# A change to a kernel

A Trainium2 kernel in raw Bass. Each change is traced through the code before it is run; then its result is given, and at the end why.

## The inputs

The reference program's inputs, by name, type and shape:

~~~text
L0_attn_hidden_states: float32 [8, 512, 128]
L0_attn_Wq: float32 [128, 128]
L0_attn_Wk: float32 [128, 128]
L0_attn_Wv: float32 [128, 128]
L0_attn_Wg: float32 [128, 128]
L0_attn_Wo: float32 [128, 128]
L0_attn_lepe_w: float32 [128, 1, 5]
L0_attn_lepe_b: float32 [128]
L0_ffn_shared_gate: float32 [256, 128]
L0_ffn_shared_up: float32 [256, 128]
L0_ffn_shared_down: float32 [128, 256]
L0_ffn_gate_w: float32 [8, 128, 256]
L0_ffn_up_w: float32 [8, 128, 256]
L0_ffn_down_w: float32 [8, 256, 128]
L0_ffn_router_w: float32 [8, 128]
L0_ffn_routing_bias: float32 [8]
~~~

## The kernel

This version passes the check below. Parts that the changes do not touch are left out, as marked.

~~~python
from contextlib import ExitStack
import numpy as np
import concourse.bass as bass
from concourse import mybir
P = 128
ALU = mybir.AluOpType
ACT = mybir.ActivationFunctionType
AX = mybir.AxisListType
F32 = mybir.dt.float32
F32R = mybir.dt.float32r
BF16 = mybir.dt.bfloat16
I32 = mybir.dt.int32
B, S, D = 8, 512, 128
T = S // P
NH, DK = 8, 16
E = 8
I = 256
HALVES = I // P
GU = 2 * I
EW = 2 * GU + I
TAPS = 5
PAD = TAPS // 2
VW = D + 2
EPS = 1e-5
LN_LINKS = 3
ROUTE_LINKS = 15
PLACE_LINKS = 8
PER_DMA = 0.4
STARTS = (-2.6, -2.2, 3.0, 4.0, 11.0, 13.0, 22.0, 24.0)
NA = 5
GROUPS = {1: ((0, 2), (2, 4), (4, 6), (6, 8)), 3: ((0, 2), (2, 4), (4, 6), (6, 8))}
NG = {l: len(GROUPS[l]) for l in (1, 3)}
XT, XB, HB, YB, GB = 4, 6, 4, 3, 2
YG = 3
def blocks(l, g):
    first, end = GROUPS[l][g]
    return 2 * T * (end - first) + E - 1
def pairs(l, g):
    return (blocks(l, g) + 1) // 2
def group_of(l, b):
    return next(g for g, (first, end) in enumerate(GROUPS[l]) if first <= b < end)
class Plan:
    def __init__(self):
        self.units, self.stage, self.load_at = [], {}, {}
        self.special, self.ready, self.pool = [], {}, 0.0
        st = self.stage
        for b, t in enumerate(STARTS):
            st["ln", 1, b], st["root", 1, b], st["shift", 1, b], st["norm", 1, b] = t, t + 0.2, t + 0.4, t + 0.5
# ... lines 49 to 75 left out
    def router(self, l, b, t):
        st = self.stage
        st["logits", l, b], st["bias", l, b] = t, t + 0.2
        g = group_of(l, b)
        if b + 1 == GROUPS[l][g][1]:
            st["clamp", l, g], st["sigmoid", l, g] = t + 0.3, t + 0.4
            st["probs", l, g], st["rank", l, g] = t + 0.6, t + 0.9
            self.scatter(l, g, t + 1.3)
    def scatter(self, l, g, t):
        st = self.stage
        st["count", l, g], st["place", l, g], st["table", l, g], st["weigh", l, g] = t, t + 0.2, t + 0.5, t + 0.8
        self.pool = max(t + 0.6, self.pool)
        for n in range(2 * T * (GROUPS[l][g][1] - GROUPS[l][g][0])):
            st["scatter", l, g, n] = self.pool
            self.pool += PER_DMA
        self.ready[l, g] = self.pool + 0.5
    def gather(self, l, g, t):
        st = self.stage
        self.pool = max(t, self.pool)
        for b in range(*GROUPS[l][g]):
            for n in range(2 * T):
                st["gather", l, b, n] = self.pool
                self.pool += PER_DMA
            st["combine", l, b] = self.pool + 0.8
            st["store", b] = self.pool + 1.5
    def norm(self, l, b, t):
        st = self.stage
        st["ln", l, b], st["root", l, b], st["shift", l, b], st["norm", l, b] = t, t + 0.6, t + 1.0, t + 1.1
        st["turn", l, b], st["hi", l, b], st["lo", l, b] = t + 1.5, t + 1.7, t + 1.9
    def before_attention(self, b, t):
        self.norm(2, b, t)
        self.special.append((t + 2.2, ("A", b, "KV")))
    def attention(self, b, which, k):
# ... lines 109 to 115 left out
        else:
# ... lines 117 to 123 left out
            self.special += [(k + 8, ("S", 3, b, 0)), (k + 8.1, ("S", 3, b, 1))]
    def tenth(self, name, *key):
        return int(round(10 * self.stage[(name, *key)]))
def build(nc, x, wq, wqp, wk, wv, wg, wo, lepe_w, lepe_b, sgate, sup, sdown, gate_w, up_w, down_w,
          router, rbias, cos_f, sin_f, cos_t, sin_t, blockmask, headmask, expand, tri, ident_in, earlier,
          block_rows, rising, out):
    plan = Plan()
    units = plan.units
    slot_of = {u: k for k, u in enumerate(units) if u}
    routed = [u for u in units if u and u[0] == "R"]
    nth_routed = {u: n for n, u in enumerate(routed)}
    hidden_units = [u for u in units if u and u[0] in "RS"]
    nth_hidden = {u: n for n, u in enumerate(hidden_units)}
    shared = [u[1:3] for u in units if u and u[0] == "S" and u[3] == 1]
    nth_shared = {lb: n for n, lb in enumerate(shared)}
    nth_unit = {u: n for n, u in enumerate([u for u in units if u])}
    turns = sorted([(l, b) for l in (1, 2, 3) for b in range(B)], key=lambda lb: plan.stage[("turn", *lb)])
    xt_of = {lb: n % XT for n, lb in enumerate(turns)}
    first_slot = int(np.floor(min(plan.stage.values())))
    end_slot = int(np.ceil(max(plan.stage.values()))) + 3
    def last_reader(l, b):
        return ("A", b, "VG") if l == 2 else ("S", l, b, 1)
    with ExitStack() as ctx:
        def sb(name, shape, dt=F32):
            return ctx.enter_context(nc.sbuf_tensor(name, shape, dt))
        def ps(name, shape=(P, 512)):
            return ctx.enter_context(nc.psum_tensor(name, list(shape), F32))
        def sem(name):
            return ctx.enter_context(nc.semaphore(name))
        gu = [ps(f"gu{i}", (P, 2, 512)) for i in range(2)]
        ht_ps = ps("ht_ps")
        xt_ps = ps("xt_ps")
        m0, m1 = ps("misc0"), ps("misc1")
        w = sb("w", [P, E, EW])
        w_flat = w[:].rearrange("p e n -> p (e n)")
        sw_hi, sw_lo = sb("sw_hi", [P, GU], F32R), sb("sw_lo", [P, GU], F32R)
# ... lines 160 to 164 left out
        QQ, KV, VG = slice(0, 2 * D), slice(2 * D, 4 * D), slice(3 * D, 5 * D)
# ... lines 166 to 176 left out
        NBMAX = max(2 * pairs(l, g) for l in (1, 3) for g in range(NG[l]))
        rows_sb = sb("rows_sb", [P, NBMAX])
        rising_sb = sb("rising_sb", [P, E])
        X = sb("X", [P, B, T, D])
        xn = sb("xn", [P, B, T, D])
# ... lines 182 to 187 left out
        groups = [(l, g) for l in (1, 3) for g in range(NG[l])]
        tiles = {(l, g): T * (GROUPS[l][g][1] - GROUPS[l][g][0]) for l, g in groups}
# ... lines 190 to 192 left out
        places = {lg: sb("places%d_%d" % lg, [P, 2, tiles[lg]], I32) for lg in groups}
        offsets = {lg: sb("offsets%d_%d" % lg, [P, 2 * pairs(*lg)], I32) for lg in groups}
        TMAX = max(tiles.values())
# ... lines 196 to 222 left out
        sorted_rows = [nc.dram_tensor(f"x_sorted{g}", [n, D], F32).ap() for g, n in enumerate(room)]
        x_sorted = {(l, g): sorted_rows[g][0:2 * pairs(l, g) * P] for l, g in groups}
        y_sorted = {lg: nc.dram_tensor("y_sorted%d_%d" % lg, [2 * pairs(*lg) * P, D], F32).ap() for lg in groups}
# ... lines 226 to 246 left out
        xt_hi_done = {l: sem(f"xt_hi_done{l}") for l in (1, 2, 3)}
        xt_lo_done = {l: sem(f"xt_lo_done{l}") for l in (1, 2, 3)}
        logits_ready = {l: sem(f"logits_ready{l}") for l in (1, 3)}
        bias_link = {l: sem(f"bias_link{l}") for l in (1, 3)}
        logits_read = {l: sem(f"logits_read{l}") for l in (1, 3)}
        clamped = {l: sem(f"clamped{l}") for l in (1, 3)}
        sig_done = {l: sem(f"sig_done{l}") for l in (1, 3)}
        route_link = {l: sem(f"route_link{l}") for l in (1, 3)}
        chosen_done = {l: sem(f"chosen_done{l}") for l in (1, 3)}
        weigh_link = {l: sem(f"weigh_link{l}") for l in (1, 3)}
        counts_ready = {l: sem(f"counts_ready{l}") for l in (1, 3)}
        counts_read = {l: sem(f"counts_read{l}") for l in (1, 3)}
        place_link = {l: sem(f"place_link{l}") for l in (1, 3)}
        places_done = {l: sem(f"places_done{l}") for l in (1, 3)}
        offsets_done = {l: sem(f"offsets_done{l}") for l in (1, 3)}
        scattered = {lg: sem("scattered%d_%d" % lg) for lg in groups}
        gathered = [sem(f"gathered{b}") for b in range(B)]
        q_cos_done, q_sin_done, q_rot_done = sem("q_cos_done"), sem("q_sin_done"), sem("q_rot_done")
        k_copied, k_link, k_rot_done = sem("k_copied"), sem("k_link"), sem("k_rot_done")
        vT_done, v_tok_done, og_done = sem("vT_done"), sem("v_tok_done"), sem("og_done")
        kv_ready, kv_bd_done, den_ready, den_link = sem("kv_ready"), sem("kv_bd_done"), sem("den_ready"), sem("den_link")
        rden_done, rdenT_ready, rdenT_done, rbc_ready, rbc_done = (sem(n) for n in (
            "rden_done", "rdenT_ready", "rdenT_done", "rbc_ready", "rbc_done"))
        conv0_done, conv_link, num_ready, att_done = sem("conv0_done"), sem("conv_link"), sem("num_ready"), sem("att_done")
        o_sum_done, oT_done, proj_ready = sem("o_sum_done"), sem("oT_done"), sem("proj_ready")
        stored = sem("stored")
        def wait(eng, s, value):
            if value > 0:
                eng.wait_ge(s, value)
        def update(l, b, step):
            early = plan.tenth("combine", l, b) < 10 * (slot_of["S", l, b, 1] + 2) + 2
            order = (("first", "second", "shared") if early else ("shared", "first", "second"))
            if step == "attention":
                return 4
            return (0 if l == 1 else 4) + order.index(step) + 1
        def freed(k):
            u = units[k]
            if u is None:
                return None
            if u[0] == "R":
                return (y_copied, nth_routed[u] + 1), (h_done, nth_hidden[u] + 1)
            if u[0] == "S":
                return (h_done, nth_hidden[u] + 1), (h_done, nth_hidden[u] + 1)
            b = u[1]
            return {"Q": ((q_cos_done, b + 1), (q_sin_done, b + 1)), "VG": ((vT_done, b + 1), (og_done, b + 1)),
                    "KV": ((v_tok_done, b + 1), (v_tok_done, b + 1))}[u[2]]
        def place(*items):
            at = {}
            for tenth, pieces in sorted(items, key=lambda item: item[0]):
                at.setdefault(tenth, []).extend(pieces if isinstance(pieces, tuple) else (pieces,))
            return at
        def unit_at(k):
            return units[k] if 0 <= k < len(units) else None
        def run(at, fixed):
            for tenth in range(10 * first_slot, 10 * end_slot):
                if tenth % 10 in fixed:
                    fixed[tenth % 10](tenth // 10)
                for piece in at.get(tenth, ()):
                    piece()
        block = ctx.enter_context(nc.Block())
        aw_raw, router_raw = raw_attn[:, 0:NA * D], raw_attn[:, NA * D:]
        @block.sync
        def _(sp):
            def load_x(b):
                sp.dma_start(X[:, b], x[b].rearrange("(t p) d -> p t d", p=P)).then_inc(x_loaded[b], 16)
            def load_pair(u):
                def piece():
                    _, l, g, n = u
                    r = nth_routed[u]
                    if n == 0:
                        sp.wait_ge(scattered[l, g], 16 * 2 * tiles[l, g])
                    wait(sp, xbt_ready, r - XB + 1)
                    sp.dma_start(xb[r % XB][:], x_sorted[l, g][2 * n * P:2 * (n + 1) * P].rearrange("(j p) d -> p j d", p=P)
                                 ).then_inc(xb_loaded[r % XB], 16)
                return piece
            def store_pair(k):
                u = unit_at(k - 2)
                if not u or u[0] != "R":
                    return
                _, l, g, n = u
                r = nth_routed[u]
                sp.wait_ge(y_copied, r + 1)
                sp.dma_start(y_sorted[l, g][2 * n * P:2 * (n + 1) * P].rearrange("(j p) d -> p j d", p=P),
                             ys[r % YB][:]).then_inc(y_stored[r % YB], 16)
            def store_out(b):
                def piece():
                    sp.wait_ge(updated[b], 7)
                    sp.dma_start(out[b].rearrange("(t p) d -> p t d", p=P), X[:, b]).then_inc(stored, 16)
                return piece
            def blank(g):
                sp.wait_ge(zero_set, 1)
                width = yg[1][:].rearrange("p k t d -> p (k t d)").shape[-1]
                rows = sorted_rows[g].rearrange("(p n) d -> p (n d)", p=P)
                for at in range(0, room[g], width):
                    n = min(width, room[g] - at)
                    sp.dma_start(rows[:, at:at + n], yg[1][:].rearrange("p k t d -> p (k t d)")[:, 0:n]
                                 ).then_inc(blanked[g], 16)
            load_x(0)
            sp.dma_start(router_raw, router).then_inc(router_loaded, 16)
            sp.dma_start(ident[:], ident_in).then_inc(ident_loaded, 16)
            sp.dma_start(rbias_sb[:], rbias.rearrange("(o e) -> o e", o=1).to_broadcast([P, E])).then_inc(ident_loaded, 16)
            sp.dma_start(tri_sb[:].rearrange("p e j -> p (e j)"), tri.to_broadcast([P, E * E])).then_inc(ident_loaded, 16)
            sp.dma_start(earlier_raw[:], earlier).then_inc(ident_loaded, 16)
            sp.dma_start(rows_sb[:], block_rows[:, 0:NBMAX].to_broadcast([P, NBMAX])).then_inc(ident_loaded, 16)
            sp.dma_start(rising_sb[:], rising.to_broadcast([P, E])).then_inc(ident_loaded, 16)
            load_x(1)
            sp.dma_start(raw[:, E, 0:I], sgate).then_inc(shared_loaded, 16)
            sp.dma_start(raw[:, E, I:GU], sup).then_inc(shared_loaded, 16)
            sp.dma_start(swd[:].rearrange("p (s d) -> p s d", s=HALVES),
                         sdown.rearrange("(s p) d -> p s d", p=P)).then_inc(shared_loaded, 16)
# ... lines 357 to 360 left out
            for n in range(E // 2):
                pair = slice(2 * n, 2 * n + 2)
                sp.dma_start(raw[:, pair, 0:I], gate_w[pair].rearrange("e p n -> p e n")).then_inc(w_loaded[n], 16)
                sp.dma_start(raw[:, pair, I:GU], up_w[pair].rearrange("e p n -> p e n")).then_inc(w_loaded[n], 16)
                for e in range(2 * n, 2 * n + 2):
                    sp.dma_start(w[:, e, 2 * GU:].rearrange("p (s d) -> p s d", s=HALVES),
                                 down_w[e].rearrange("(s p) d -> p s d", p=P)).then_inc(w_loaded[n], 16)
                load_x(4 + n)
            for o, src in enumerate((wq, wqp, wk, wv, wg)):
                sp.dma_start(aw_raw[:, o * D:(o + 1) * D], src).then_inc(attn_loaded, 16)
            for dst, src in ((wo_sb[:], wo), (taps[:], lepe_w.rearrange("d o k -> d (o k)")),
                             (tap_bias[:], lepe_b.rearrange("(d o) -> d o", o=1)),
# ... lines 373 to 375 left out
                             (bmask[:], blockmask), (hmask[:], headmask), (expd[:], expand)):
                sp.dma_start(dst, src).then_inc(const_loaded, 16)
            items = [(int(round(10 * plan.load_at[u[1:]])), load_pair(u)) for u in routed]
            items += [(plan.tenth("store", b), store_out(b)) for b in range(B)]
            run(place(*items), {3: store_pair})
            sp.wait_ge(stored, 16 * B)
        @block.tensor
        def _(pe):
            held = {}
            def take(bank, done, value):
                if bank in held:
                    pe.wait_ge(*held[bank])
                held[bank] = (done, value)
            def product3(dst, w_h, w_l, m_h, m_l, start, stop):
                pe.matmul(dst, w_h, m_h, start=start, stop=False)
                pe.matmul(dst, w_l, m_h, start=False, stop=False)
                return pe.matmul(dst, w_h, m_l, start=False, stop=stop)
            expert = {}
            def find_experts(k):
                u = unit_at(k + 2)
                if not u or u[0] != "R":
                    return
                _, l, g, n = u
                if n == 0:
                    pe.wait_ge(offsets_done[l], g + 1)
                    if l == 1 and g == 0:
                        pe.wait_ge(w_lo_done, E)
                _, expert[nth_routed[u]] = nc.values_load_multi_w_load_instructions(
                    offsets[l, g][0:1, 2 * n:2 * n + 2], engines=[mybir.EngineType.PE], min_val=0, max_val=(E - 1) * EW)
            def pair_turn(k):
                u = unit_at(k + 1)
                if not u or u[0] != "R":
                    return
                _, l, g, n = u
                r = nth_routed[u]
                pe.wait_ge(xb_loaded[r % XB], 16 * (r // XB + 1))
                wait(pe, xbt_lo_done, r)
                for j in range(2):
                    mm = pe.transpose(xt_ps[:, j * P:(j + 1) * P], xb[r % XB][:, j], ident[:])
                mm.then_inc(xbt_ready, 1)
# ... lines 416 to 457 left out
            def hidden_turn(k):
                u = unit_at(k - 1)
                if not u or u[0] != "R":
                    return
                pe.wait_ge(h_done, nth_hidden[u] + 1)
                take("ht", hT_done, nth_routed[u] + 1)
                for q in range(4):
                    mm = pe.transpose(ht_ps[:, q * P:(q + 1) * P], hs[nth_hidden[u] % HB][:, q * P:(q + 1) * P], ident[:])
                mm.then_inc(hT_ready, 1)
# ... lines 467 to 492 left out
            def xn_turn(l, b):
                def piece():
                    pe.wait_ge(xn_done[l], b + 1)
                    take("m1", xt_lo_done[l], b + 1)
                    for t in range(T):
                        mm = pe.transpose(m1[:, t * P:(t + 1) * P], xn[:, b, t], ident[:])
                    mm.then_inc(xnT_ready[l], 1)
                return piece
            def logits(l, b):
                def piece():
                    pe.wait_ge(xt_lo_done[l], b + 1)
                    take("m0", logits_read[l], b + 1)
                    hi, lo = xt_hi[xt_of[l, b]], xt_lo[xt_of[l, b]]
                    for t in range(T):
                        at = slice(t * P, (t + 1) * P)
                        pe.matmul(m0[:, 2 * t * E:2 * (t + 1) * E], hi[:, at],
                                  router_cut[:].rearrange("p r e -> p (r e)"), start=True, stop=False)
                        mm = pe.matmul(m0[:, 2 * t * E:(2 * t + 1) * E], lo[:, at], router_cut[:, 0], start=False, stop=True)
                    mm.then_inc(logits_ready[l], 1)
                return piece
            def count(l, g):
                def piece():
                    pe.wait_ge(chosen_done[l], g + 1)
                    pe.wait_ge(earlier_done, 1)
                    take("m0", counts_read[l], g + 1)
                    n = tiles[l, g]
                    c = chosen[l, g]
                    pe.matmul(m0[:, 0:(n + 1) * E], earlier_bf[:], c[:].rearrange("p t e -> p (t e)"),
                              start=True, stop=False)
                    for t in range(n):
                        mm = pe.matmul(m0[:, (t + 1) * E:(n + 1) * E].rearrange("p (t e) -> p t e", e=E), ones_bf[:],
                                       c[:, t:t + 1, :].to_broadcast([P, n - t, E]), start=False, stop=t == n - 1)
                    mm.then_inc(counts_ready[l], 1)
                return piece
            def kv(b):
                def piece():
                    pe.wait_ge(k_rot_done, b + 1)
                    pe.wait_ge(v_tok_done, b + 1)
                    take("m0", kv_bd_done, b + 1)
                    for t in range(T):
                        mm = pe.matmul(m0[:, 0:VW], k_rot[:, t, :], v_tok[:, t, :], start=t == 0, stop=t == T - 1)
                    mm.then_inc(kv_ready, 1)
                return piece
            def denominators(b):
                def piece():
                    pe.wait_ge(kv_bd_done, b + 1)
                    pe.wait_ge(q_rot_done, b + 1)
                    take("m1", den_link, b + 1)
                    for t in range(T):
                        mm = pe.matmul(m1[:, t * NH:(t + 1) * NH], q_rot[:, t * P:(t + 1) * P], ks_bd[:],
                                       start=True, stop=True)
                    mm.then_inc(den_ready, 1)
                return piece
            def rden_turn(b):
                def piece():
                    pe.wait_ge(rden_done, b + 1)
                    take("m0", rdenT_done, b + 1)
                    pe.transpose(m0[0:T * NH, 0:P], rden[:], ident[:]).then_inc(rdenT_ready, 1)
                return piece
            def spread(b):
                def piece():
                    pe.wait_ge(rdenT_done, b + 1)
                    take("m1", rbc_done, b + 1)
                    for t in range(T):
                        mm = pe.matmul(m1[:, t * P:(t + 1) * P], expd[:, t, :], rdenT[:], start=True, stop=True)
                    mm.then_inc(rbc_ready, 1)
                return piece
            def numerators(b):
                def piece():
                    pe.wait_ge(kv_bd_done, b + 1)
                    pe.wait_ge(q_rot_done, b + 1)
                    take("m0", att_done, b + 1)
                    pe.matmul(m0[:], kv_bd[:], q_rot, start=True, stop=True).then_inc(num_ready, 1)
                return piece
            def out_project(b):
                def piece():
                    pe.wait_ge(oT_done, b + 1)
                    take("m0", updated[b], 4)
                    for t in range(T):
                        mm = pe.matmul(m0[:, t * D:(t + 1) * D], oT[:, t * P:(t + 1) * P], wo_sb[:],
                                       start=True, stop=True)
                    mm.then_inc(proj_ready, 1)
                return piece
# ... lines 576 to 587 left out
        def _(act):
            def copy(dst, src, ready, value, done, *free):
                def piece():
                    act.wait_ge(ready, value)
                    for s, n in free:
                        wait(act, s, n)
                    nc.scalar.activation(dst, src, ACT.Copy).then_inc(done, 1)
                return piece
            def y_copy(k):
                u = unit_at(k - 2)
                if not u or u[0] != "R":
                    return
                r = nth_routed[u]
                act.wait_ge(y_ready, r + 1)
                wait(act, y_stored[r % YB], 16 * (r // YB))
                nc.scalar.activation(ys[r % YB][:].rearrange("p j d -> p (j d)"), gu[k % 2][:, 0, 0:2 * D],
                                     ACT.Copy).then_inc(y_copied, 1)
            def pair_hi(k):
                u = unit_at(k + 1)
                if not u or u[0] != "R":
                    return
                r = nth_routed[u]
                act.wait_ge(xbt_ready, r + 1)
                if r >= 2:
                    act.wait_ge(gu_ready, nth_unit[routed[r - 2]] + 1)
                nc.scalar.activation(xbt_hi[r % 2][:], xt_ps[:, 0:2 * P], ACT.Copy).then_inc(xbt_hi_done, 1)
            def silu(k):
                u = unit_at(k)
                if not u or u[0] == "A":
                    return
                n = nth_hidden[u]
                act.wait_ge(gu_ready, nth_unit[u] + 1)
                wait(act, h_done, n - GB + 1)
                if u[0] == "R":
                    src, dst = gu[k % 2][:, :, 0:I], gs[n % GB][:].rearrange("p (j i) -> p j i", j=2)
                else:
                    src, dst = gu[k % 2][:, 0], gs[n % GB][:]
                nc.scalar.activation(dst, src, ACT.Silu).then_inc(silu_done, 1)
            def hT_copy(k):
                u = unit_at(k - 1)
                if not u or u[0] != "R":
                    return
                r = nth_routed[u]
                act.wait_ge(hT_ready, r + 1)
                wait(act, y_ready, r - 1)
                nc.scalar.activation(hT[r % 2][:], ht_ps[:], ACT.Copy).then_inc(hT_done, 1)
            def round_xn(l, b):
                n = turns.index((l, b))
                free = ()
                if n >= XT:
                    free = ((gu_ready, nth_unit[last_reader(*turns[n - XT])] + 1),)
                return copy(xt_hi[xt_of[l, b]][:], m1[:], xnT_ready[l], b + 1, xt_hi_done[l], *free)
            def normalize(l, b):
                def piece():
                    act.wait_ge(shift_done[l], b + 1)
                    if l > 1:
                        act.wait_ge(xnT_ready[l - 1], b + 1)
                    if l == 2:
                        g = group_of(1, b)
                        act.wait_ge(scattered[1, g], 16 * 2 * tiles[1, g])
                    for t in range(T):
                        ins = nc.scalar.activation(xn[:, b, t], X[:, b, t], ACT.Identity, bias=shifts[:, l, b % 2, t:t + 1],
                                                   scale=rstd[:, l, b % 2, t:t + 1])
                    ins.then_inc(xn_done[l], 1)
                return piece
            def sigmoids(l, g):
                def piece():
                    n = tiles[l, g]
                    act.wait_ge(clamped[l], g + 1)
                    nc.scalar.activation(pt[:, 0, 0:n], neg[:, 0:n], ACT.Silu)
                    nc.scalar.activation(pt[:, 1, 0:n], pos[:, 0:n], ACT.Tanh, scale=0.5).then_inc(sig_done[l], 1)
                return piece
            def tokens(b, which):
                u = ("A", b, "KV")
                src = gu[slot_of[u] % 2][:].rearrange("p j (t w d) -> p (j t) w d", t=2, w=2)
                if which == 0:
                    return copy(k_tok, src[:, :, 0], gu_ready, nth_unit[u] + 1, k_copied, (k_link, 2 * b),
                                (w_lo_done, E))
                return copy(v_tok[:, :, 0:D], src[:, :, 1], gu_ready, nth_unit[u] + 1, v_tok_done, (kv_ready, b), (pads_set, 1))
            def values_T(b):
                def piece():
                    u = ("A", b, "VG")
                    act.wait_ge(gu_ready, nth_unit[u] + 1)
                    wait(act, conv_link, 4 * (b - 1))
                    wait(act, att_done, b - 1)
                    act.wait_ge(pads_set, 1)
                    nc.scalar.activation(vT[b % 2][:, PAD:PAD + S], gu[slot_of[u] % 2][:, 0], ACT.Copy,
                                         accum_out=vsum[b % 2][:]).then_inc(vT_done, 1)
                return piece
            def out_gate(b):
                u = ("A", b, "VG")
                return copy(ogate[b % 2][:], gu[slot_of[u] % 2][:, 1], gu_ready, nth_unit[u] + 1, og_done, (oT_done, b - 1))
            def first_tap(b):
                def piece():
                    act.wait_ge(vT_done, b + 1)
                    wait(act, o_sum_done, b)
                    if b == 0:
                        act.wait_ge(const_loaded, 160)
                    nc.scalar.activation(conv, vT[b % 2][:, 0:S], ACT.Identity, bias=tap_bias[:, 0:1],
                                         scale=taps[:, 0:1]).then_inc(conv0_done, 1)
                return piece
            act.wait_ge(router_loaded, 16)
            nc.scalar.activation(router_cut[:, 0], router_raw, ACT.Copy).then_inc(router_hi_done, 1)
            act.wait_ge(shared_loaded, 48)
            nc.scalar.activation(sw_hi[:], raw[:, E], ACT.Copy).then_inc(shared_hi_done, 1)
            act.wait_ge(ident_loaded, 96)
            nc.scalar.activation(earlier_bf[:], earlier_raw[:], ACT.Copy).then_inc(earlier_done, 1)
            def cut_weights(e):
                def piece():
                    act.wait_ge(w_loaded[e // 2], 64)
                    nc.scalar.activation(w[:, e, 0:GU].bitcast(F32R), raw[:, e], ACT.Copy).then_inc(w_hi_done, 1)
                return piece
# ... lines 700 to 712 left out
        def _(pool):
            half = DK // 2
            def heads(ap, a, b):
                return ap.rearrange("p t (h d) -> p t h d", h=NH)[:, :, :, a:b]
            def table(ap, a, b):
                return ap[:].rearrange("p t (o d) -> p t o d", o=1)[:, :, :, a:b].to_broadcast([P, T, NH, b - a])
            def rope(b):
                def cos_part():
                    pool.wait_ge(k_copied, b + 1)
                    wait(pool, kv_ready, b)
                    nc.gpsimd.tensor_tensor(heads(k_rot[:], 0, DK), heads(k_tok, 0, DK), table(cost, 0, DK), ALU.mult)
                def sin_part():
                    nc.gpsimd.tensor_tensor(heads(ks_, 0, half), heads(k_tok, half, DK), table(sint, 0, half),
                                            ALU.mult).then_inc(k_link, 1)
                    nc.gpsimd.tensor_tensor(heads(ks_, half, DK), heads(k_tok, 0, half), table(sint, half, DK),
                                            ALU.mult).then_inc(k_link, 1)
                def add_parts():
                    pool.wait_ge(k_link, 2 * b + 2)
                    nc.gpsimd.tensor_tensor(k_rot[:], k_rot[:], ks_, ALU.add).then_inc(k_rot_done, 1)
                return cos_part, sin_part, add_parts
            def add_q(b):
                def piece():
                    pool.wait_ge(q_cos_done, b + 1)
                    pool.wait_ge(q_sin_done, b + 1)
                    wait(pool, num_ready, b)
                    nc.gpsimd.tensor_tensor(q_rot, qc, qs, ALU.add).then_inc(q_rot_done, 1)
                return piece
            def root(l, b):
                def piece():
                    pool.wait_ge(ln_link[l], (b + 1) * LN_LINKS)
                    nc.gpsimd.tensor_tensor(rstd[:, l, b % 2], ve[:, l, b % 2], minus_half[:], ALU.pow).then_inc(rstd_done[l], 1)
                return piece
            def scatter(l, g, n):
                def piece():
                    first = GROUPS[l][g][0]
                    t, k = n // 2, n % 2
                    b = first + t // T
                    pool.wait_ge(xn_done[l], b + 1)
                    pool.wait_ge(places_done[l], g + 1)
                    if n == 0 and l == 1:
                        pool.wait_ge(blanked[g], 16 * -(-room[g] // (2 * T * D)))
                    if n == 0 and l == 3 and g < NG[1]:
                        pool.wait_ge(xbt_ready, nth_routed["R", 1, g, pairs(1, g) - 1] + 1)
                    nc.gpsimd.indirect_dma_start(
                        x_sorted[l, g], bass.IndirectOffsetOnAxis(places[l, g][:, k, t:t + 1], 0),
                        xn[:, b, t % T], None).then_inc(scattered[l, g], 16)
                return piece
            def gather(l, b, n):
                def piece():
                    g = group_of(l, b)
                    first = GROUPS[l][g][0]
                    k, t = n // T, n % T
                    slot = b % YG
                    if n == 0:
                        r = nth_routed["R", l, g, pairs(l, g) - 1]
                        for i in range(YB):
                            pool.wait_ge(y_stored[i], 16 * ((r - i) // YB + 1))
                        old = (l, b - YG) if b >= YG else ((1, max(c for c in range(B) if c % YG == slot)) if l == 3 else None)
                        if old:
                            pool.wait_ge(updated[old[1]], update(*old, "second"))
                    at = (b - first) * T + t
                    nc.gpsimd.indirect_dma_start(
                        yg[slot][:, k, t], None, y_sorted[l, g],
                        bass.IndirectOffsetOnAxis(places[l, g][:, k, at:at + 1], 0)).then_inc(gathered[b], 16)
                return piece
            nc.gpsimd.memset(yg[1][:], 0.0).then_inc(zero_set, 1)
            nc.gpsimd.memset(minus_half[:], -0.5).then_inc(half_set, 1)
            nc.gpsimd.memset(ones_bf[:], 1.0).then_inc(ones_set, 1)
            nc.gpsimd.memset(vT[0][:], 0.0)
            nc.gpsimd.memset(vT[1][:], 0.0)
            nc.gpsimd.memset(v_tok[:], 1.0).then_inc(pads_set, 1)
            pool.wait_ge(half_set, 1)
            def cut_weights(e):
                def piece():
                    pool.wait_ge(w_hi_done, e + 1)
                    nc.gpsimd.tensor_tensor(w[:, e, GU:2 * GU].bitcast(F32R), raw[:, e], w[:, e, 0:GU],
                                            ALU.subtract).then_inc(w_lo_done, 1)
                return piece
            items = [(2 + 3 * e, cut_weights(e)) for e in range(E)]
            items += [(plan.tenth("root", l, b), root(l, b)) for l, b in turns]
            for l, g in groups:
                items += [(plan.tenth("scatter", l, g, n), scatter(l, g, n)) for n in range(2 * tiles[l, g])]
            for b in range(B):
# ... lines 796 to 799 left out
        def _(dve):
            v = nc.vector
            def chain(s, base):
                made = []
                def link(issue):
                    n = len(made)
                    def piece():
                        if base + n > 0:
                            dve.wait_ge(s, base + n)
                        issue().then_inc(s, 1)
                    made.append(piece)
                    return piece
                link.made = made
                return link
            def pair_lo(k):
                u = unit_at(k + 1)
                if not u or u[0] != "R":
                    return
                r = nth_routed[u]
                dve.wait_ge(xbt_hi_done, r + 1)
                if r >= 2:
                    dve.wait_ge(gu_ready, nth_unit[routed[r - 2]] + 1)
                v.tensor_tensor(xbt_lo[r % 2][:], xt_ps[:, 0:2 * P], xbt_hi[r % 2][:].bitcast(F32),
                                ALU.subtract).then_inc(xbt_lo_done, 1)
            def hidden(k):
# ... lines 825 to 835 left out
                if u[0] == "R":
                    v.tensor_tensor(hs[n % HB][:].rearrange("p (j i) -> p j i", j=2),
                                    gs[n % GB][:].rearrange("p (j i) -> p j i", j=2), gu[k % 2][:, :, I:GU],
                                    ALU.mult).then_inc(h_done, 1)
                else:
                    v.tensor_tensor(hs[n % HB][:], gs[n % GB][:], gu[k % 2][:, 1], ALU.mult).then_inc(h_done, 1)
            def flat(ap):
                return ap.rearrange("p t d -> p (t d)")
            def add_shared(k):
                u = unit_at(k - 2)
                if not u or u[0] != "S" or u[3] == 0:
                    return
                _, l, b, _ = u
                dve.wait_ge(shared_ready, nth_shared[l, b] + 1)
                wait(dve, updated[b], update(l, b, "shared") - 1)
                v.scalar_tensor_tensor(out=flat(X[:, b]), in0=ht_ps[:], scalar=0.5, in1=flat(X[:, b]),
                                       op0=ALU.mult, op1=ALU.add).then_inc(updated[b], 1)
            def combine(l, b):
                def part(k, step):
                    def piece():
                        if k == 0:
                            dve.wait_ge(gathered[b], 16 * 2 * T * (1 if l == 1 else 2))
                            dve.wait_ge(weigh_link[l], 3 * (group_of(l, b) + 1))
                        wait(dve, updated[b], update(l, b, step) - 1)
                        at = (b - GROUPS[l][group_of(l, b)][0]) * T
                        for t in range(T):
                            ins = v.scalar_tensor_tensor(out=X[:, b, t], in0=yg[b % YG][:, k, t],
                                                         scalar=wsel[l, group_of(l, b)][:, k, at + t:at + t + 1], in1=X[:, b, t],
                                                         op0=ALU.mult, op1=ALU.add)
                        ins.then_inc(updated[b], 1)
                    return piece
                return part(0, "first"), part(1, "second")
            def ln(l, b):
                link = chain(ln_link[l], b * LN_LINKS)
                m = mv[:, l, b % 2]
                def partial():
                    if l == 1:
                        dve.wait_ge(x_loaded[b], 16)
                    else:
                        dve.wait_ge(updated[b], 3 if l == 2 else 4)
                    for t in range(T):
                        ins = v.bn_stats(stats[:, t, :], X[:, b, t, :])
                    return ins
                def aggregate():
                    for t in range(T):
                        ins = v.bn_aggr(m[:, t, :], stats[:, t, :])
                    return ins
                moments = (link(partial), link(aggregate),
                           link(lambda: v.tensor_scalar(ve[:, l, b % 2], m[:, :, 1], EPS, None, ALU.add)))
                def shift():
                    dve.wait_ge(rstd_done[l], b + 1)
                    v.scalar_tensor_tensor(out=shifts[:, l, b % 2], in0=m[:, :, 0], scalar=-1.0, in1=rstd[:, l, b % 2],
                                           op0=ALU.mult, op1=ALU.mult).then_inc(shift_done[l], 1)
                return moments, shift
            def cut_xn(l, b):
                def piece():
                    dve.wait_ge(xt_hi_done[l], b + 1)
                    i = xt_of[l, b]
                    n = turns.index((l, b))
                    if n >= XT:
                        dve.wait_ge(gu_ready, nth_unit[last_reader(*turns[n - XT])] + 1)
                    v.tensor_tensor(xt_lo[i][:], m1[:], xt_hi[i][:].bitcast(F32), ALU.subtract).then_inc(xt_lo_done[l], 1)
                return piece
            def biased(l, b):
                def piece():
                    g = group_of(l, b)
                    t0 = (b - GROUPS[l][g][0]) * T
                    halves = m0[:, 0:2 * T * E].rearrange("p (t r e) -> p t r e", t=T, r=2)
                    rows = L[:, t0:t0 + T]
                    dve.wait_ge(logits_ready[l], b + 1)
                    v.tensor_tensor(rows, halves[:, :, 0],
                                    rbias_sb[:].rearrange("p (o e) -> p o e", o=1).to_broadcast([P, T, E]),
                                    ALU.add).then_inc(bias_link[l], 1)
                    dve.wait_ge(bias_link[l], b + 1)
                    v.tensor_tensor(rows, rows, halves[:, :, 1], ALU.add).then_inc(logits_read[l], 1)
                return piece
            def route(l, g):
# ... lines 913 to 915 left out
                def spread(ap):
                    return ap.rearrange("p (t o) -> p t o", o=1).to_broadcast([P, n, E])
                first_wins = rising_sb[:].rearrange("p (o e) -> p o e", o=1).to_broadcast([P, n, E])
                def clamp():
                    dve.wait_ge(logits_read[l], end)
                    v.tensor_scalar(neg[:, 0:n], L[:, 0:n], -1.0, None, ALU.min)
                    v.tensor_scalar(pos[:, 0:n], L[:, 0:n], -1.0, None, ALU.max).then_inc(clamped[l], 1)
                def inverse():
                    dve.wait_ge(clamped[l], g + 1)
                    return v.reciprocal(pt[:, 2, 0:n], neg[:, 0:n])
                def branches():
                    dve.wait_ge(sig_done[l], g + 1)
                    v.tensor_tensor(pt[:, 0, 0:n], pt[:, 0, 0:n], pt[:, 2, 0:n], ALU.mult)
                    return v.tensor_scalar(pt[:, 1, 0:n], pt[:, 1, 0:n], 0.5, 0.5, ALU.mult, ALU.add)
                def branch_of():
                    v.scalar_tensor_tensor(out=pt[:, 0, 0:n], in0=L[:, 0:n], scalar=-1.0, in1=pt[:, 0, 0:n],
                                           op0=ALU.is_lt, op1=ALU.mult)
                    return v.scalar_tensor_tensor(out=pt[:, 1, 0:n], in0=L[:, 0:n], scalar=-1.0, in1=pt[:, 1, 0:n],
                                                  op0=ALU.is_ge, op1=ALU.mult)
                def best(k, src):
                    return (link(lambda: v.tensor_reduce(top[:, k], src, AX.X, ALU.max)),
                            link(lambda: v.tensor_tensor(found[:, 0:n], src, spread(top[:, k]), ALU.is_equal)),
                            link(lambda: v.tensor_tensor(found[:, 0:n], found[:, 0:n], first_wins, ALU.mult)),
                            link(lambda: v.tensor_reduce(lead[:, 0:n], found[:, 0:n], AX.X, ALU.max)),
                            link(lambda: v.tensor_tensor(oh[:, k], first_wins, spread(lead[:, 0:n]), ALU.is_equal)))
# ... lines 941 to 947 left out
                def choose():
                    dve.wait_ge(route_link[l], (g + 1) * ROUTE_LINKS)
                    v.memset(chosen[l, g][:, n], 0.0)
                    v.tensor_tensor(chosen[l, g][:, 0:n], oh[:, 0], oh[:, 1], ALU.add).then_inc(chosen_done[l], 1)
# ... lines 952 to 959 left out
            def positions(l, g):
# ... lines 961 to 964 left out
                def up_to_block():
                    dve.wait_ge(counts_ready[l], g + 1)
                    return v.tensor_scalar(padded[:], count[:, n], float(P - 1), None, ALU.add)
                def based():
                    dve.wait_ge(place_link[l], g * PLACE_LINKS + 4)
                    v.tensor_tensor(place_f[:, 0:n], count[:, 0:n],
                                    base[:].rearrange("p (o e) -> p o e", o=1).to_broadcast([P, n, E]),
                                    ALU.add).then_inc(counts_read[l], 1)
                def pick():
                    dve.wait_ge(counts_read[l], g + 1)
                    return v.tensor_tensor(sel_f[:, :, 0:n], onehot[l, g][:],
                                           place_f[:, 0:n].rearrange("p (o t) e -> p o t e", o=1).to_broadcast([P, 2, n, E]),
                                           ALU.mult)
                def reduce():
                    return v.tensor_reduce(spot_f[:, :, 0:n], sel_f[:, :, 0:n], AX.X, ALU.add)
                def whole():
                    dve.wait_ge(place_link[l], g * PLACE_LINKS + 6)
                    v.tensor_copy(places[l, g][:], spot_f[:, :, 0:n]).then_inc(places_done[l], 1)
                spots = (link(up_to_block),
                         link(lambda: v.tensor_scalar(padded[:], padded[:], 7, 7, ALU.logical_shift_right,
# ... lines 985 to 990 left out
                def reach():
                    return v.tensor_tensor(reached[:, 0:nb],
                                           rows_sb[:, 0:nb].rearrange("p (n o) -> p n o", o=1).to_broadcast([P, nb, E]),
                                           base[:].rearrange("p (o e) -> p o e", o=1).to_broadcast([P, nb, E]), ALU.is_ge)
                def offset():
                    dve.wait_ge(place_link[l], (g + 1) * PLACE_LINKS)
                    v.tensor_scalar(offsets[l, g][:], nexp[:, 0:nb], -1.0, float(EW), ALU.add,
                                    ALU.mult).then_inc(offsets_done[l], 1)
# ... lines 999 to 1001 left out
            def q_part(b, j, table, dst, done):
                def piece():
                    u = ("A", b, "Q")
                    dve.wait_ge(gu_ready, nth_unit[u] + 1)
                    wait(dve, q_rot_done, b)
                    if b == 0:
                        dve.wait_ge(const_loaded, 160)
                        dve.wait_ge(w_lo_done, E)
                    v.tensor_tensor(dst, gu[slot_of[u] % 2][:, j], table[:], ALU.mult).then_inc(done, 1)
                return piece
            def add_tap(b, j):
                def piece():
                    if j == 1:
                        dve.wait_ge(conv0_done, b + 1)
                    else:
                        dve.wait_ge(conv_link, (TAPS - 1) * b + j - 1)
                    v.scalar_tensor_tensor(out=conv, in0=vT[b % 2][:, j:j + S], scalar=taps[:, j:j + 1], in1=conv,
                                           op0=ALU.mult, op1=ALU.add).then_inc(conv_link, 1)
                return piece
            def mask_kv(b):
                def piece():
                    dve.wait_ge(kv_ready, b + 1)
                    wait(dve, num_ready, b)
                    v.tensor_tensor(kv_bd[:], m0[:, 0:D], bmask[:], ALU.mult)
                    v.tensor_scalar(ks_bd[:], hmask[:], m0[:, D:D + 1], None, ALU.mult).then_inc(kv_bd_done, 1)
                return piece
            def invert(b):
                def piece():
                    dve.wait_ge(den_ready, b + 1)
                    v.tensor_scalar(den[:], m1[:, 0:T * NH], float(S), None, ALU.add).then_inc(den_link, 1)
                    dve.wait_ge(den_link, b + 1)
                    wait(dve, rdenT_ready, b)
                    v.reciprocal(rden[:], den[:]).then_inc(rden_done, 1)
                return piece
            def attend(b):
                def piece():
                    dve.wait_ge(num_ready, b + 1)
                    dve.wait_ge(rbc_done, b + 1)
                    dve.wait_ge(vT_done, b + 1)
                    wait(dve, oT_done, b)
                    v.scalar_tensor_tensor(out=att, in0=m0[:], scalar=vsum[b % 2][:, 0:1], in1=rden_bc,
                                           op0=ALU.add, op1=ALU.mult).then_inc(att_done, 1)
                return piece
            def apply_gate(b):
                def piece():
                    dve.wait_ge(att_done, b + 1)
                    dve.wait_ge(conv_link, 4 * b + 4)
                    v.tensor_tensor(att, att, conv, ALU.add).then_inc(o_sum_done, 1)
                    dve.wait_ge(o_sum_done, b + 1)
                    dve.wait_ge(og_done, b + 1)
                    wait(dve, proj_ready, b)
                    v.tensor_tensor(oT, att, ogate[b % 2][:], ALU.mult).then_inc(oT_done, 1)
                return piece
            def add_attention(b):
                def piece():
                    dve.wait_ge(proj_ready, b + 1)
                    dve.wait_ge(updated[b], 3)
                    v.tensor_tensor(flat(X[:, b]), m0[:], flat(X[:, b]), ALU.add).then_inc(updated[b], 1)
                return piece
            dve.wait_ge(router_hi_done, 1)
            v.tensor_tensor(router_cut[:, 1], router_raw, router_cut[:, 0].bitcast(F32), ALU.subtract).then_inc(router_lo_done, 1)
            def cut_shared():
                dve.wait_ge(shared_hi_done, 1)
                v.tensor_tensor(sw_lo[:], raw[:, E], sw_hi[:].bitcast(F32), ALU.subtract).then_inc(shared_lo_done, 1)
            def cut_attn():
                dve.wait_ge(attn_hi_done, 1)
                v.tensor_tensor(aw_lo[:], aw_raw, aw_hi[:].bitcast(F32), ALU.subtract).then_inc(attn_lo_done, 1)
            def consts():
                dve.wait_ge(ident_loaded, 96)
                dve.wait_ge(ones_set, 1)
# ... lines 1072 to 1093 left out
def shape_constants():
# ... lines 1095 to 1106 left out
    return {
        "cos_f": np.ascontiguousarray(np.tile(cos, (1, NH)).T), "sin_f": np.ascontiguousarray(np.tile(sin, (1, NH)).T),
# ... lines 1109 to 1118 left out
def kernel(**inputs):
# ... lines 1120 to 1135 left out
    for name, array in arrays.items():
        named[f"{name}_dram"] = np.ascontiguousarray(array)
        args[name] = nc.dram_tensor(f"{name}_dram", array.shape, F32, kind="ExternalInput").ap()
    args["out"] = nc.dram_tensor("out_dram", [B, S, D], F32, kind="ExternalOutput").ap()
# ... lines 1140 to 1143 left out
~~~

## The check

Each version is built for the chip and then run in the instruction-level simulator with its race detector on. The run must end, and the outputs must be finite and agree with the reference within bounds. A version can fail by a data race, a semaphore race, a deadlock, NaN or inf, wrong values, a read of memory that it has not written, or a refusal by the build. The simulator fills memory that was never written with NaN and refuses most reads of bytes that still belong to an earlier tile.

## Change 1, to the kernel above

~~~diff
--- before.py
+++ after.py
@@ -25,7 +25,7 @@
 LN_LINKS = 3
 ROUTE_LINKS = 15
 PLACE_LINKS = 8
-PER_DMA = 0.4
+PER_DMA = 0.6
 STARTS = (-2.6, -2.2, 3.0, 4.0, 11.0, 13.0, 22.0, 24.0)
 NA = 5
 GROUPS = {1: ((0, 2), (2, 4), (4, 6), (6, 8)), 3: ((0, 2), (2, 4), (4, 6), (6, 8))}
@@ -141,6 +141,8 @@
     xt_of = {lb: n % XT for n, lb in enumerate(turns)}
     first_slot = int(np.floor(min(plan.stage.values())))
     end_slot = int(np.ceil(max(plan.stage.values()))) + 3
+    moves = [key for key in plan.stage if key[0] == "scatter"] + [key for key in plan.stage if key[0] == "gather"]
+    nth_move = {key: n for n, key in enumerate(sorted(moves, key=lambda key: plan.tenth(*key)))}
     def last_reader(l, b):
         return ("A", b, "VG") if l == 2 else ("S", l, b, 1)
     with ExitStack() as ctx:
@@ -259,8 +261,7 @@
         place_link = {l: sem(f"place_link{l}") for l in (1, 3)}
         places_done = {l: sem(f"places_done{l}") for l in (1, 3)}
         offsets_done = {l: sem(f"offsets_done{l}") for l in (1, 3)}
-        scattered = {lg: sem("scattered%d_%d" % lg) for lg in groups}
-        gathered = [sem(f"gathered{b}") for b in range(B)]
+        landed = [sem(f"landed{i}") for i in range(2)]
         q_cos_done, q_sin_done, q_rot_done = sem("q_cos_done"), sem("q_sin_done"), sem("q_rot_done")
         k_copied, k_link, k_rot_done = sem("k_copied"), sem("k_link"), sem("k_rot_done")
         vT_done, v_tok_done, og_done = sem("vT_done"), sem("v_tok_done"), sem("og_done")
@@ -273,6 +274,10 @@
         def wait(eng, s, value):
             if value > 0:
                 eng.wait_ge(s, value)
+        def moved(eng, name, l, g, n):
+            count = nth_move[name, l, g, n] + 1
+            wait(eng, landed[0], 16 * ((count + 1) // 2))
+            wait(eng, landed[1], 16 * (count // 2))
         def update(l, b, step):
             early = plan.tenth("combine", l, b) < 10 * (slot_of["S", l, b, 1] + 2) + 2
             order = (("first", "second", "shared") if early else ("shared", "first", "second"))
@@ -314,7 +319,7 @@
                     _, l, g, n = u
                     r = nth_routed[u]
                     if n == 0:
-                        sp.wait_ge(scattered[l, g], 16 * 2 * tiles[l, g])
+                        moved(sp, "scatter", l, g, 2 * tiles[l, g] - 1)
                     wait(sp, xbt_ready, r - XB + 1)
                     sp.dma_start(xb[r % XB][:], x_sorted[l, g][2 * n * P:2 * (n + 1) * P].rearrange("(j p) d -> p j d", p=P)
                                  ).then_inc(xb_loaded[r % XB], 16)
@@ -644,7 +649,7 @@
                         act.wait_ge(xnT_ready[l - 1], b + 1)
                     if l == 2:
                         g = group_of(1, b)
-                        act.wait_ge(scattered[1, g], 16 * 2 * tiles[1, g])
+                        moved(act, "scatter", 1, g, 2 * tiles[1, g] - 1)
                     for t in range(T):
                         ins = nc.scalar.activation(xn[:, b, t], X[:, b, t], ACT.Identity, bias=shifts[:, l, b % 2, t:t + 1],
                                                    scale=rstd[:, l, b % 2, t:t + 1])
@@ -747,6 +752,8 @@
                     first = GROUPS[l][g][0]
                     t, k = n // 2, n % 2
                     b = first + t // T
+                    move = nth_move["scatter", l, g, n]
+                    wait(pool, landed[move % 2], 16 * (move // 2))
                     pool.wait_ge(xn_done[l], b + 1)
                     pool.wait_ge(places_done[l], g + 1)
                     if n == 0 and l == 1:
@@ -755,7 +762,7 @@
                         pool.wait_ge(xbt_ready, nth_routed["R", 1, g, pairs(1, g) - 1] + 1)
                     nc.gpsimd.indirect_dma_start(
                         x_sorted[l, g], bass.IndirectOffsetOnAxis(places[l, g][:, k, t:t + 1], 0),
-                        xn[:, b, t % T], None).then_inc(scattered[l, g], 16)
+                        xn[:, b, t % T], None).then_inc(landed[move % 2], 16)
                 return piece
             def gather(l, b, n):
                 def piece():
@@ -771,9 +778,11 @@
                         if old:
                             pool.wait_ge(updated[old[1]], update(*old, "second"))
                     at = (b - first) * T + t
+                    move = nth_move["gather", l, b, n]
+                    wait(pool, landed[move % 2], 16 * (move // 2))
                     nc.gpsimd.indirect_dma_start(
                         yg[slot][:, k, t], None, y_sorted[l, g],
-                        bass.IndirectOffsetOnAxis(places[l, g][:, k, at:at + 1], 0)).then_inc(gathered[b], 16)
+                        bass.IndirectOffsetOnAxis(places[l, g][:, k, at:at + 1], 0)).then_inc(landed[move % 2], 16)
                 return piece
             nc.gpsimd.memset(yg[1][:], 0.0).then_inc(zero_set, 1)
             nc.gpsimd.memset(minus_half[:], -0.5).then_inc(half_set, 1)
@@ -854,7 +863,7 @@
                 def part(k, step):
                     def piece():
                         if k == 0:
-                            dve.wait_ge(gathered[b], 16 * 2 * T * (1 if l == 1 else 2))
+                            moved(dve, "gather", l, b, 2 * T - 1)
                             dve.wait_ge(weigh_link[l], 3 * (group_of(l, b) + 1))
                         wait(dve, updated[b], update(l, b, step) - 1)
                         at = (b - GROUPS[l][group_of(l, b)][0]) * T
~~~

### Trace

1. The diff, hunk by hunk.
   - `PER_DMA` goes from 0.4 to 0.6. This moves stage times of scatter, gather, combine and store, plus `ready`.
   - `moves` and `nth_move` are new. They number all scatters and gathers by their tenth.
   - `scattered[l, g]` and `gathered[b]` go. `landed[0]` and `landed[1]` come.
   - `moved(eng, name, l, g, n)` is new. It waits on both semaphores.
   - `load_pair` waits through `moved` on the group's last scatter before `x_sorted` is read.
   - `normalize`, for l = 2, does the same before `xn` is overwritten.
   - `scatter` gains a Pool wait on `landed[move % 2]` and increments that semaphore.
   - `gather` gains the same for writes into `yg[slot]`.
   - `combine` waits through `moved` on gather 2T-1 = 7 of its b.

2. Counts. T = 4, and each group has two batches, so `tiles` = 8 and a group has 16 scatters. Eight groups give 128 scatters. Each (l, b) has 8 gathers, so 16 pairs give 128. The total is 256 moves, numbered 0 to 255, with 128 on each semaphore. The last value is 16 * 128 = 2048. The old largest values were 256 each. No fault can be derived from 2048.

3. Does `nth_move` equal Pool's issue order? If two moves shared a tenth, `sorted` would break the tie by the order of `moves` and `place` by the order of `items`. In `scatter` and `gather` the stage is `self.pool`, followed by `self.pool += PER_DMA`. Apart from the initial `0.0`, the only other assignments printed are `max(t + 0.6, self.pool)` and `max(t, self.pool)`, so it never goes back. Neighbours are at least 0.6 apart, and `int(round(10 * ...))` gives values at least 5 apart. There are no ties. `run` walks every tenth from `first_slot` to `end_slot`, which come from all stages. The gather items are in the omitted lines 796 to 799; whether they use `plan.tenth("gather", l, b, n)` cannot be read there, though these are the keys that `moves` uses.

4. Are the increments of one semaphore ordered? The Trainium skill, in its DMA page, warns that two DMAs in flight on one semaphore can fill a count with partial increments.
   - Move 0: the wait value is 0, so it is skipped; it raises `landed[0]` to 16.
   - Move 1: the value is 16 * 0, skipped; it raises `landed[1]` to 16.
   - Move 2: waits for `landed[0]` >= 16, then raises it to 32.
   - Move 3: waits for `landed[1]` >= 16.
   - Move 100: waits for `landed[0]` >= 800, which is moves 0, 2, ..., 98 (50 of them).
   - Move 255: waits for `landed[1]` >= 2032, which is 127 moves.

   At most one move per semaphore is in flight. Each threshold is a full multiple of 16 that only one set of increments can reach.

5. Does `moved` cover the right moves? For nth = 15, count = 16, it waits for `landed[0]` >= 128 and `landed[1]` >= 128, that is eight moves on each. For nth = 14, count = 15, it waits for 128 on semaphore 0 and 112 on semaphore 1: moves 0 to 14 exactly. For nth = 255 it waits for 2048 and 2048. For nth = 0 the second value is 0 and is skipped. Within a group n = 15 has the largest stage time, so naming it covers all 16 scatters; n = 7 covers all 8 gathers likewise. The waits are thus at least as strong as the old ones. The old layer-3 factor of 2 on `gathered[b]` is covered because layer-1 moves have smaller numbers.

6. Keys and names. `moved(sp, "scatter", l, g, ...)` reads key `("scatter", l, g, n)`; the gather call passes b in the third place, matching `("gather", l, b, n)`. `wait` is defined just above. `move` is local to each `piece`, so no late binding mixes values. No printed line still uses `scattered` or `gathered`.

7. Can the stronger waits close a cycle? SP, ACT and DVE now wait for moves earlier than their own group. Pool issues those before the group's last move anyway, in queue order, so only their completion is added, and a DMA once issued waits on no semaphore. Pool's new wait names only a move already issued. No new edge points to a later Pool item. More `root` and `rope` items may be held up, but only by time.

8. Memory reuse.
   - `xn[:, b]`: layer 2 waits for all 16 scatters of the group, and layer 3 follows through `xnT_ready[2]`.
   - `x_sorted` at layer 3: the wait on `xbt_ready` for the last pair of layer 1 stands, and that implies the loads landed.
   - `yg[slot]`: the wait on `updated[old[1]]` stands. Slot 0 holds b = 0, 3, 6; for b = 6 the old user is (l, 3).
   - Two scatters in flight read `xn` and write different rows by `places`, as up to 16 could earlier.
   - The zeros in `yg[1]` are read by `blank(g)`, while gather for b = 1 overwrites them. Each layer-1 group's first scatter waits `blanked[g]`. If all layer-1 scatters precede the first gather in the plan, this closes it. Where they are called is in `__init__`, partly left out. `self.pool` is monotone in call order.

9. Does the new plan break a fixed order? `update` chooses `early` by `plan.tenth("combine", ...) < 10 * (slot + 2) + 2`, so it is recomputed. The risk is a "second" part placed at a later tenth than the shared add while "first" lies before it: DVE would then wait for its own later instruction. The tenths of the parts are omitted, so this stays open. A second exposure is XT = 4: `round_xn` and `cut_xn` wait on `gu_ready` of `last_reader(*turns[n - XT])`, which must be a unit placed before that turn. The placement loop in `__init__`, `attention`, `down` and `front` is partly left out. The printed stages take later times from `self.pool`, so units are fed by `ready` and shift with it. Nothing printed shows an inversion.

10. Operands and space. No tensor, access pattern or dtype changes. The semaphore count falls by 8 + 8 and rises by 2. SBUF and PSUM are unaffected.

11. Weighing. The riskiest new access is a shared completion count across different DMAs. It closes by `wait(pool, landed[move % 2], 16 * (move // 2))` and the tie-free numbering. The remaining danger is a deadlock from the retimed plan, in lines that cannot be read. The forecast is a pass.

Verdict before the run: it passes the check (chance of passing: 80 in 100).

### Result

The version passed the check. It also gave the right result on a Trainium2 chip.

## Why change 1 passed

A near version failed with a semaphore race:

~~~text
SemaphoreRace: Pool (I-12155) waits for semaphore $209 scattered1_0 >= 16, which can be met by Pool (I-12139) (incremented it to 16) and also by Pool (I-12148) (incremented it to 32): on hardware the wait may pass after either.
~~~

From that version to this one (the hunks that bear on the fault; 3 others are left out):

~~~diff
--- before.py
+++ after.py
@@ -142,4 +142,6 @@
     first_slot = int(np.floor(min(plan.stage.values())))
     end_slot = int(np.ceil(max(plan.stage.values()))) + 3
+    moves = [key for key in plan.stage if key[0] == "scatter"] + [key for key in plan.stage if key[0] == "gather"]
+    nth_move = {key: n for n, key in enumerate(sorted(moves, key=lambda key: plan.tenth(*key)))}
     def last_reader(l, b):
         return ("A", b, "VG") if l == 2 else ("S", l, b, 1)
@@ -260,6 +262,5 @@
         places_done = {l: sem(f"places_done{l}") for l in (1, 3)}
         offsets_done = {l: sem(f"offsets_done{l}") for l in (1, 3)}
-        scattered = {lg: sem("scattered%d_%d" % lg) for lg in groups}
-        gathered = [sem(f"gathered{b}") for b in range(B)]
+        landed = [sem(f"landed{i}") for i in range(2)]
         q_cos_done, q_sin_done, q_rot_done = sem("q_cos_done"), sem("q_sin_done"), sem("q_rot_done")
         k_copied, k_link, k_rot_done = sem("k_copied"), sem("k_link"), sem("k_rot_done")
@@ -274,4 +275,8 @@
             if value > 0:
                 eng.wait_ge(s, value)
+        def moved(eng, name, l, g, n):
+            count = nth_move[name, l, g, n] + 1
+            wait(eng, landed[0], 16 * ((count + 1) // 2))
+            wait(eng, landed[1], 16 * (count // 2))
         def update(l, b, step):
             early = plan.tenth("combine", l, b) < 10 * (slot_of["S", l, b, 1] + 2) + 2
@@ -748,5 +753,6 @@
                     t, k = n // 2, n % 2
                     b = first + t // T
-                    wait(pool, scattered[l, g], 16 * (n - 1))
+                    move = nth_move["scatter", l, g, n]
+                    wait(pool, landed[move % 2], 16 * (move // 2))
                     pool.wait_ge(xn_done[l], b + 1)
                     pool.wait_ge(places_done[l], g + 1)
@@ -757,5 +763,5 @@
                     nc.gpsimd.indirect_dma_start(
                         x_sorted[l, g], bass.IndirectOffsetOnAxis(places[l, g][:, k, t:t + 1], 0),
-                        xn[:, b, t % T], None).then_inc(scattered[l, g], 16)
+                        xn[:, b, t % T], None).then_inc(landed[move % 2], 16)
                 return piece
             def gather(l, b, n):
@@ -773,8 +779,9 @@
                             pool.wait_ge(updated[old[1]], update(*old, "second"))
                     at = (b - first) * T + t
-                    wait(pool, gathered[b], 16 * (n - 1 + (0 if l == 1 else 2 * T)))
+                    move = nth_move["gather", l, b, n]
+                    wait(pool, landed[move % 2], 16 * (move // 2))
                     nc.gpsimd.indirect_dma_start(
                         yg[slot][:, k, t], None, y_sorted[l, g],
-                        bass.IndirectOffsetOnAxis(places[l, g][:, k, at:at + 1], 0)).then_inc(gathered[b], 16)
+                        bass.IndirectOffsetOnAxis(places[l, g][:, k, at:at + 1], 0)).then_inc(landed[move % 2], 16)
                 return piece
             nc.gpsimd.memset(yg[1][:], 0.0).then_inc(zero_set, 1)
~~~

The likeliest break is a wait for a partial count while a later DMA on the same semaphore is in flight. The near version did this. Its `wait(pool, scattered[l, g], 16 * (n - 1))` first acts at n = 2 with value 16. By then scatters 0 and 1 have both been issued without a wait on that semaphore between them, and both increment `scattered[l, g]`. The message names these: >= 16 "can be met by" the increment to 16 "and also by" the increment to 32.

The passing version increments `landed[move % 2]` and waits first with `wait(pool, landed[move % 2], 16 * (move // 2))`. Move 2 waits for `landed[0]` >= 16 while only move 0 has incremented it; move 1 uses `landed[1]`. Every earlier move of the same parity has landed before the next is issued, so each multiple of 16 has one meaning. The prefix waits in `moved` rest on this, and on `nth_move` matching Pool's issue order.

For its scatters, the kernel before the change had one semaphore per group but waited only for the group's full 256, which needs all 16 scatters. The rule comes from the message and from the Trainium skill's DMA page: two DMAs in flight on one semaphore can fill a count early, so where a wait takes a partial count each in-flight slot needs its own.

The trace in hindsight. Step 4 decided it, with step 3 supplying the issue order; 256 moves, 128 per semaphore, 800 and 2032 all recount correctly. One side remark in step 8 is false: "as up to 16 could earlier". In the earlier kernel no scatter waited on `scattered`, so scatters of more than one group could be in flight; nothing printed capped them at 16. It does no harm to the argument. Steps 3, 8 and 9 left doubts on unseen lines: the gather items, the call order in `__init__`, and the tenths of the combine parts. The simulator pass settles them for the simulator; the right result on the chip shows that the run ended there too, with 2048 reached on each semaphore.

To carry over. When intermediate waits are added to a stream of DMAs, count how many DMAs on the awaited semaphore can be in flight at each wait. With two in flight, alternate two semaphores by issue number and check that the numbering equals the queue's issue order.
